# A change to a kernel

A Trainium2 kernel in raw Bass. Each change is traced through the code before it is run; then its result is given, and at the end why.

## The inputs

From the reference program:

~~~python
kernel_name = 'mk_dlrm_tower_d1_rec_r8_d5c9ba'
~~~

The reference program's inputs, by name, type and shape:

~~~text
dense_ctx: float32 [512, 16]
ids: int32 [512, 40]
tbl_0: float32 [1250, 32]
tbl_1: float32 [1250, 32]
tbl_2: float32 [12500, 32]
tbl_3: float32 [12500, 32]
tbl_4: float32 [1250, 32]
tbl_5: float32 [1000, 32]
tbl_6: float32 [12500, 32]
tbl_7: float32 [125000, 32]
tbl_8: float32 [1250, 32]
tbl_9: float32 [125000, 32]
tbl_10: float32 [1000, 32]
tbl_11: float32 [1000, 32]
tbl_12: float32 [1000, 32]
tbl_13: float32 [1000, 32]
tbl_14: float32 [12500, 32]
tbl_15: float32 [1000, 32]
tbl_16: float32 [125000, 32]
tbl_17: float32 [12500, 32]
tbl_18: float32 [12500, 32]
tbl_19: float32 [1000, 32]
tbl_20: float32 [125000, 32]
tbl_21: float32 [1250, 32]
tbl_22: float32 [125000, 32]
tbl_23: float32 [1000, 32]
tbl_24: float32 [1250, 32]
tbl_25: float32 [12500, 32]
tbl_26: float32 [1000, 32]
tbl_27: float32 [1250, 32]
tbl_28: float32 [125000, 32]
tbl_29: float32 [12500, 32]
tbl_30: float32 [12500, 32]
tbl_31: float32 [1250, 32]
tbl_32: float32 [1000, 32]
tbl_33: float32 [1250, 32]
tbl_34: float32 [1250, 32]
tbl_35: float32 [12500, 32]
tbl_36: float32 [1000, 32]
tbl_37: float32 [1250, 32]
tbl_38: float32 [12500, 32]
tbl_39: float32 [1000, 32]
W_top1: float32 [796, 512]
b_top1: float32 [512]
W_top2: float32 [512, 256]
b_top2: float32 [256]
W_top3: float32 [256, 1]
L0_rec_bilinear_matrices: float32 [780, 32, 32]
~~~

## The kernel

This version passes the check below.

~~~python
from contextlib import ExitStack
import numpy as np
import concourse.bass as bass
from concourse import mybir
F32 = mybir.dt.float32
F32R = mybir.dt.float32r
I32 = mybir.dt.int32
ALU = mybir.AluOpType
ACT = mybir.ActivationFunctionType
P = 128
D = 32
FB = P // D
B = 512
BT = B // P
F = 40
NK = F // FB
F_PAIRS = F * (F - 1) // 2
DENSE = 16
N1, N2 = 512, 256
M1, M2 = N1 // P, N2 // P
ROWS = [1250, 1250, 12500, 12500, 1250, 1000, 12500, 125000, 1250, 125000, 1000, 1000, 1000, 1000, 12500, 1000, 125000,
        12500, 12500, 1000, 125000, 1250, 125000, 1000, 1250, 12500, 1000, 1250, 125000, 12500, 12500, 1250, 1000, 1250,
        1250, 12500, 1000, 1250, 12500, 1000]
OH_BLOCKS = 2
OH_ROWS = 1000
OH_CHUNKS = 8
OH_P = OH_ROWS // OH_CHUNKS
OH_FIELDS = [f for f in range(F) if ROWS[f] == OH_ROWS][:FB * OH_BLOCKS]
ORDER = OH_FIELDS + [f for f in range(F) if f not in OH_FIELDS]
def tile_plan():
    tiles = []
    for k in range(NK):
        for s in range(FB):
            targets = list(range(k if s == 0 else k + 1))
            tiles += [(k, s, i) for i in (targets if s % 2 == 0 else targets[::-1])]
    return tiles
TILES = tile_plan()
NT = len(TILES)
NG = NT // 2
assert NT % 2 == 0
NBURST = -(-NT // FB)
BPC = D // FB
NC = -(-NBURST // BPC)
SLOTS = NK * (NK + 1) // 2
LAST_GROUP = {}
FIRST_TILE = {}
for _t, (_k, _s, _i) in enumerate(TILES):
    LAST_GROUP[_k, _s] = _t // 2
    FIRST_TILE.setdefault((_k, _s), _t)
E_RING, W_RING, WS_RING, PROD_RING, OH_RING = 4, 2, 5, 4, 8
XT_AFTER = {2: 0, 3: 1, 4: 4, 5: 6, 6: 8, 7: 9, 8: 8, 9: 8}
SEL_AFTER = {2: 2, 3: 3, 4: 6, 5: 8, 6: 10, 7: 11, 8: 10, 9: 10}
def step_plan():
    of_block = [[] for _ in range(NK)]
    for g in range(NG):
        of_block[TILES[2 * g + 1][0]].append(g)
    steps = []
    bursts = 0
    for k in range(NK):
        for step in ("transpose", "restack"):
            if (step, k) not in steps:
                steps.append((step, k))
        for n, g in enumerate(of_block[k]):
            steps.append(("group", g))
            while 2 * bursts + 1 <= g - 2:
                steps.append(("burst", bursts))
                bursts += 1
            if XT_AFTER.get(k + 1, NG) == n:
                steps.append(("transpose", k + 1))
            if SEL_AFTER.get(k + 1, NG) == n:
                steps.append(("restack", k + 1))
    steps += [("burst", m) for m in range(bursts, NBURST)]
    return steps
STEPS = step_plan()
def z_row(t, target):
    m = t // FB
    return P * (m // BPC) + D * (t % FB) + FB * (m % BPC) + target
def dlrm_tower(nc, ids, ids_t, tables, w_pairs, dense_t, w1, b1, w2, b2, w3, out):
    ctx = ExitStack()
    with ctx:
        def sb(name, shape, dt=F32):
            return ctx.enter_context(nc.sbuf_tensor(name, shape, dt))
        def sem(name):
            return ctx.enter_context(nc.semaphore(name))
        idx = sb("idx", [P, BT * F], I32)
        emb = sb("emb", [P, E_RING, BT, P])
        tbl_oh = sb("tbl_oh", [P, FB * OH_BLOCKS, OH_CHUNKS, D])
        ids_oh = sb("ids_oh", [P, FB, B], I32)
        ramp = sb("ramp", [P, OH_CHUNKS])
        hot = sb("hot", [P, OH_RING, B])
        x_part = sb("x_part", [P, 2, 2, B], F32R)
        sel = sb("sel", [P, 2, FB, P], F32R)
        xt = sb("xt", [P, NK, B])
        mov = sb("mov", [P, 2, FB, B], F32R)
        w_raw = sb("w_raw", [P, W_RING, NK * P])
        w_hi = sb("w_hi", [P, W_RING, NK * P], F32R)
        w_lo = sb("w_lo", [P, W_RING, NK * P], F32R)
        w_st = sb("w_st", [P, WS_RING, NK * P], F32R)
        prod = sb("prod", [P, PROD_RING, 2 * B])
        ones = sb("ones", [P, BPC * D])
        ident = sb("ident", [P, P])
        zt = sb("zt", [P, NC, B])
        dense_sb = sb("dense_sb", [DENSE, B])
        w1_sb = sb("w1_sb", [P, NC, N1])
        w1d_sb = sb("w1d_sb", [DENSE, N1])
        w2_sb = sb("w2_sb", [P, M1, N2])
        w3_sb = sb("w3_sb", [P, M2])
        b1_sb = sb("b1_sb", [P, M1])
        b2_sb = sb("b2_sb", [P, M2])
        h1 = prod[:, 0:2, :].rearrange("p r (h b) -> p (r h) b", b=B)
        h2 = prod[:, 2, :].rearrange("p (h b) -> p h b", b=B)
        y_sb = prod[0:1, 3, 0:B]
        ps_t = [ctx.enter_context(nc.psum_tensor(f"ps_t{n}", [P, 2 * B], F32)) for n in range(2)]
        ps_tr = [ctx.enter_context(nc.psum_tensor(f"ps_tr{n}", [P, B], F32)) for n in range(2)]
        ps_z = [ctx.enter_context(nc.psum_tensor(f"ps_z{n}", [P, B], F32)) for n in range(2)]
        ids_in = sem("ids_in")
        gathered = [sem(f"gathered{k}") for k in range(NK)]
        w_in = [sem(f"w_in{n}") for n in range(W_RING)]
        w_hi_made, w_lo_made = sem("w_hi_made"), sem("w_lo_made")
        restacked = [sem(f"restacked{n}") for n in range(WS_RING)]
        mlp_in = sem("mlp_in")
        ident_zero, ident_made = sem("ident_zero"), sem("ident_made")
        ones_zero, ones_made = sem("ones_zero"), sem("ones_made")
        sel_zero, sel_made, ramp_made = sem("sel_zero"), sem("sel_made"), sem("ramp_made")
        ids_oh_in = [sem(f"ids_oh_in{k}") for k in range(OH_BLOCKS)]
        tbl_in = [sem(f"tbl_in{k}") for k in range(OH_BLOCKS)]
        hot_made, hot_used = sem("hot_made"), sem("hot_used")
        x_hi_made, x_lo_made = sem("x_hi_made"), sem("x_lo_made")
        transposed = sem("transposed")
        moved = sem("moved")
        t_made = sem("t_made")
        multiplied = sem("multiplied")
        summed = sem("summed")
        z_moved = sem("z_moved")
        h1_made, h1_act, h1_dve = sem("h1_made"), sem("h1_act"), sem("h1_dve")
        h2_made, h2_act, h2_dve = sem("h2_made"), sem("h2_act"), sem("h2_dve")
        y_made, y_moved, y_out = sem("y_made"), sem("y_moved"), sem("y_out")
        block = ctx.enter_context(nc.Block())
        def slot0(k):
            return k * (k + 1) // 2
        @block.sync
        def _(sp):
            sp.dma_start(idx[:, :].rearrange("p (t f) -> p t f", t=BT),
                         ids.rearrange("(t p) f -> p t f", p=P)).then_inc(ids_in, 16)
            def load_weights(k):
                n = (k + 1) * P
                if k >= W_RING:
                    sp.wait_ge(w_hi_made, k - W_RING + 1)
                    sp.wait_ge(w_lo_made, k - W_RING + 1)
                sp.dma_start(w_raw[:, k % W_RING, 0:n],
                             w_pairs[:, slot0(k) * P:slot0(k) * P + n]).then_inc(w_in[k % W_RING], 16)
            for k in range(W_RING):
                load_weights(k)
                if k < OH_BLOCKS:
                    for s in range(FB):
                        sp.dma_start(tbl_oh[0:OH_P, FB * k + s, :, :],
                                     tables[ORDER[FB * k + s]].rearrange("(p c) d -> p c d", c=OH_CHUNKS)).then_inc(tbl_in[k], 16)
            for k in range(NK):
                n = (k + 1) * P
                for s in range(FB):
                    stage = FB * k + s
                    slot = stage % WS_RING
                    if s == 0:
                        sp.wait_ge(w_hi_made, k + 1)
                        sp.wait_ge(w_lo_made, k + 1)
                    if stage >= WS_RING:
                        before = divmod(stage - WS_RING, FB)
                        if before in LAST_GROUP:
                            sp.wait_ge(t_made, LAST_GROUP[before] + 1)
                        else:
                            sp.wait_ge(restacked[slot], 64)
                    for c in range(4):
                        part = w_hi if c < 2 else w_lo
                        sp.dma_start(w_st[c * D:(c + 1) * D, slot, 0:n].bitcast(F32),
                                     part[s * D:(s + 1) * D, k % W_RING, 0:n].bitcast(F32)).then_inc(restacked[slot], 16)
                if k + W_RING < NK:
                    load_weights(k + W_RING)
                if k == 0:
                    sp.dma_start(w1_sb[:, :, :], w1[0:NC * P, :].rearrange("(c p) n -> p c n", p=P)).then_inc(mlp_in, 16)
                    sp.dma_start(w1d_sb[:, :], w1[NC * P:NC * P + DENSE, :]).then_inc(mlp_in, 16)
                    sp.dma_start(dense_sb[:, :], dense_t).then_inc(mlp_in, 16)
                    sp.dma_start(w2_sb[:, :, :], w2.rearrange("(c p) n -> p c n", p=P)).then_inc(mlp_in, 16)
                    sp.dma_start(w3_sb[:, :], w3).then_inc(mlp_in, 16)
                    sp.dma_start(b1_sb[:, :], b1).then_inc(mlp_in, 16)
                    sp.dma_start(b2_sb[:, :], b2).then_inc(mlp_in, 16)
            sp.wait_ge(y_moved, 1)
            sp.dma_start(out.rearrange("b o -> o b"), y_sb[:, :]).then_inc(y_out, 16)
            sp.wait_ge(y_out, 16)
        MLP_LOADS = 7 * 16
        @block.gpsimd
        def _(pool):
            nc.gpsimd.memset(ident[:, :], 0.0).then_inc(ident_zero, 1)
            pool.wait_ge(ident_zero, 1)
            nc.gpsimd.affine_select(out=ident[:, :], in_=ident[:, :], compare_op=ALU.not_equal, fill=1.0,
                                    base=0, pattern=[[-1, P]], channel_multiplier=1).then_inc(ident_made, 1)
            nc.gpsimd.iota(ramp[:, :], pattern=[[1, OH_CHUNKS]], base=0, channel_multiplier=OH_CHUNKS,
                           allow_small_or_imprecise_dtypes=True).then_inc(ramp_made, 1)
            pool.wait_ge(ids_in, 16)
            for k in range(OH_BLOCKS, NK):
                if k >= OH_BLOCKS + E_RING:
                    pool.wait_ge(transposed, (FB + 1) * (k - E_RING) + 1)
                for u in range(FB):
                    field = ORDER[FB * k + u]
                    for t in range(BT):
                        at = t * F + field
                        nc.gpsimd.indirect_dma_start(
                            emb[:, k % E_RING, t, u * D:(u + 1) * D], None, tables[field],
                            bass.IndirectOffsetOnAxis(ap=idx[:, at:at + 1], axis=0)).then_inc(gathered[k], 16)
        GATHERED = FB * BT * 16
        @block.scalar
        def _(act):
            def split_weights(k):
                act.wait_ge(w_in[k % W_RING], 16 * (k // W_RING + 1))
                if k >= W_RING:
                    for stage in range(FB * (k - W_RING), FB * (k - W_RING + 1)):
                        act.wait_ge(restacked[stage % WS_RING], 64 * (stage // WS_RING + 1))
                n = (k + 1) * P
                nc.scalar.activation(w_hi[:, k % W_RING, 0:n], w_raw[:, k % W_RING, 0:n], ACT.Copy).then_inc(w_hi_made, 1)
            def load_ids(k):
                for s in range(FB):
                    at = ids_t[ORDER[FB * k + s]:ORDER[FB * k + s] + 1, :].broadcast_to([OH_P, B])
                    act.dma_start(ids_oh[0:OH_P, s, :], at).then_inc(ids_oh_in[k], 16)
            load_ids(0)
            for k in range(W_RING):
                split_weights(k)
            for what, k in STEPS:
                if what == "transpose":
                    if 1 <= k and k + 1 < NK:
                        split_weights(k + 1)
                    n = (FB + 1) * k
                    act.wait_ge(transposed, n + 1)
                    nc.scalar.activation(x_part[:, k % 2, 0, :], ps_tr[n % 2][:, :], ACT.Copy).then_inc(x_hi_made, 1)
                    nc.scalar.activation(xt[:, k, :], ps_tr[n % 2][:, :], ACT.Copy).then_inc(moved, 1)
                    if k + 1 < OH_BLOCKS:
                        act.wait_ge(hot_made, OH_CHUNKS * FB * (k + 1))
                        load_ids(k + 1)
                elif what == "restack":
                    for s in range(FB):
                        n = (FB + 1) * k + 1 + s
                        act.wait_ge(transposed, n + 1)
                        if (k - 2, s) in LAST_GROUP:
                            act.wait_ge(t_made, LAST_GROUP[k - 2, s] + 1)
                        nc.scalar.activation(mov[:, k % 2, s, :], ps_tr[n % 2][:, :], ACT.Copy).then_inc(moved, 1)
                elif what == "burst" and (k % BPC == BPC - 1 or k == NBURST - 1):
                    c = k // BPC
                    act.wait_ge(summed, k + 1)
                    nc.scalar.activation(zt[:, c, :], ps_z[c % 2][:, :], ACT.Copy).then_inc(z_moved, 1)
            act.wait_ge(mlp_in, MLP_LOADS)
            for m in range(0, M1, 2):
                act.wait_ge(h1_made, m + 1)
                nc.scalar.activation(h1[:, m, :], ps_t[m // 2][:, 0:B], ACT.Relu, bias=b1_sb[:, m:m + 1]).then_inc(h1_act, 1)
            act.wait_ge(h2_made, 1)
            nc.scalar.activation(h2[:, 0, :], ps_tr[0][:, :], ACT.Relu, bias=b2_sb[:, 0:1]).then_inc(h2_act, 1)
        @block.vector
        def _(dve):
            nc.vector.memset(ones[:, :], 0.0).then_inc(ones_zero, 1)
            dve.wait_ge(ones_zero, 1)
            nc.vector.memset(sel[:, :, :, :].bitcast(F32), 0.0).then_inc(sel_zero, 1)
            for g in range(FB):
                nc.vector.memset(ones[g * D:(g + 1) * D, g::D + FB], 1.0).then_inc(ones_made, 1)
            def split_weights(k):
                n = (k + 1) * P
                dve.wait_ge(w_hi_made, k + 1)
                if k >= W_RING:
                    for stage in range(FB * (k - W_RING), FB * (k - W_RING + 1)):
                        dve.wait_ge(restacked[stage % WS_RING], 64 * (stage // WS_RING + 1))
                nc.vector.tensor_tensor(w_lo[:, k % W_RING, 0:n], w_raw[:, k % W_RING, 0:n],
                                        w_hi[:, k % W_RING, 0:n].bitcast(F32), ALU.subtract).then_inc(w_lo_made, 1)
            dve.wait_ge(sel_zero, 1)
            dve.wait_ge(ident_made, 1)
            for part in range(2):
                for s in range(FB):
                    o = sel[:, part, s, :].rearrange("p (c a d) -> p c a d", c=2, a=2)[:, :, part, :]
                    nc.vector.tensor_copy(o, ident[:, s * D:(s + 1) * D].rearrange("p (c d) -> p c d", c=1)
                                          .broadcast_to([P, 2, D])).then_inc(sel_made, 1)
            for k in range(W_RING):
                split_weights(k)
            def one_hots(k):
                dve.wait_ge(ramp_made, 1)
                dve.wait_ge(ids_oh_in[k], FB * 16)
                for c in range(OH_CHUNKS):
                    for s in range(FB):
                        n = (k * OH_CHUNKS + c) * FB + s
                        if n >= OH_RING:
                            dve.wait_ge(hot_used, n - OH_RING + 1)
                        nc.vector.tensor_scalar(hot[0:OH_P, n % OH_RING, :], ids_oh[0:OH_P, s, :],
                                                ramp[0:OH_P, c:c + 1], None, ALU.is_equal).then_inc(hot_made, 1)
            for what, k in STEPS:
                if what == "transpose":
                    if k < OH_BLOCKS:
                        one_hots(k)
                    dve.wait_ge(x_hi_made, k + 1)
                    dve.wait_ge(moved, (FB + 1) * k + 1)
                    nc.vector.tensor_tensor(x_part[:, k % 2, 1, :], xt[:, k, :], x_part[:, k % 2, 0, :].bitcast(F32),
                                            ALU.subtract).then_inc(x_lo_made, 1)
                elif what == "restack":
                    if 1 <= k and k + 1 < NK:
                        split_weights(k + 1)
                elif what == "group":
                    g = k
                    (ka, _, ia), (kb, _, ib) = TILES[2 * g], TILES[2 * g + 1]
                    if g == 0 or kb != TILES[2 * g - 1][0]:
                        dve.wait_ge(moved, (FB + 1) * kb + 1)
                    dve.wait_ge(t_made, g + 1)
                    if g >= PROD_RING:
                        dve.wait_ge(summed, (g - PROD_RING) // 2 + 1)
                    t_in = ps_t[g % 2][:, :].rearrange("p (i b) -> p i b", i=2)
                    o = prod[:, g % PROD_RING, :].rearrange("p (i b) -> p i b", i=2)
                    if ia == ib:
                        x_in = xt[:, ia:ia + 1, :].broadcast_to([P, 2, B])
                    else:
                        x_in = xt[:, min(ia, ib):max(ia, ib) + 1, :]
                    nc.vector.tensor_tensor(o, t_in, x_in, ALU.mult).then_inc(multiplied, 1)
            dve.wait_ge(mlp_in, MLP_LOADS)
            for m in range(1, M1, 2):
                dve.wait_ge(h1_made, m + 1)
                nc.vector.tensor_scalar(h1[:, m, :], ps_t[m // 2][:, B:2 * B], b1_sb[:, m:m + 1], 0.0,
                                        ALU.add, ALU.max).then_inc(h1_dve, 1)
            dve.wait_ge(h2_made, 2)
            nc.vector.tensor_scalar(h2[:, 1, :], ps_tr[1][:, :], b2_sb[:, 1:2], 0.0,
                                    ALU.add, ALU.max).then_inc(h2_dve, 1)
            dve.wait_ge(y_made, 1)
            nc.vector.tensor_copy(y_sb[:, :], ps_z[0][0:1, :]).then_inc(y_moved, 1)
        @block.tensor
        def _(pe):
            pe.wait_ge(ident_made, 1)
            for what, k in STEPS:
                if what == "transpose":
                    n = (FB + 1) * k
                    if n >= 2:
                        pe.wait_ge(moved, n - 1)
                    if k < OH_BLOCKS:
                        pe.wait_ge(tbl_in[k], FB * 16)
                        for c in range(OH_CHUNKS):
                            for s in range(FB):
                                r = (k * OH_CHUNKS + c) * FB + s
                                pe.wait_ge(hot_made, r + 1)
                                last = nc.tensor.matmul(ps_tr[n % 2][s * D:(s + 1) * D, :], tbl_oh[0:OH_P, FB * k + s, c, :],
                                                        hot[0:OH_P, r % OH_RING, :], start=(c == 0), stop=(c == OH_CHUNKS - 1))
                                last.then_inc(hot_used, 1)
                        pe.wait_ge(hot_used, FB * OH_CHUNKS * (k + 1))
                        nc.tensor.nop().then_inc(transposed, 1)
                    else:
                        pe.wait_ge(gathered[k], GATHERED)
                        for t in range(BT):
                            last = nc.tensor.transpose(ps_tr[n % 2][:, t * P:(t + 1) * P], emb[:, k % E_RING, t, :], ident[:, :])
                        last.then_inc(transposed, 1)
                elif what == "restack":
                    pe.wait_ge(sel_made, 2 * FB)
                    pe.wait_ge(x_hi_made, k + 1)
                    pe.wait_ge(x_lo_made, k + 1)
                    for s in range(FB):
                        n = (FB + 1) * k + 1 + s
                        if n >= 2:
                            pe.wait_ge(moved, n - 1)
                        for part in range(2):
                            last = nc.tensor.matmul(ps_tr[n % 2][:, :], sel[:, part, s, :], x_part[:, k % 2, part, :],
                                                    start=(part == 0), stop=(part == 1))
                        last.then_inc(transposed, 1)
                elif what == "group":
                    g = k
                    if g >= 2:
                        pe.wait_ge(multiplied, g - 1)
                    (_, _, ia), (_, _, ib) = TILES[2 * g], TILES[2 * g + 1]
                    for t in (2 * g, 2 * g + 1):
                        kk, s, i = TILES[t]
                        stage = FB * kk + s
                        if t == FIRST_TILE[kk, s]:
                            pe.wait_ge(restacked[stage % WS_RING], 64 * (stage // WS_RING + 1))
                            pe.wait_ge(moved, (FB + 1) * kk + s + 2)
                        half = (t % 2) if ia <= ib else 1 - t % 2
                        last = nc.tensor.matmul(ps_t[g % 2][:, half * B:(half + 1) * B],
                                                w_st[:, stage % WS_RING, i * P:(i + 1) * P],
                                                mov[:, kk % 2, s, :], start=True, stop=True)
                    last.then_inc(t_made, 1)
                elif what == "burst":
                    m = k
                    if m == 0:
                        pe.wait_ge(ones_made, FB)
                    pe.wait_ge(multiplied, min(2 * m + 2, NG))
                    c, v = divmod(m, BPC)
                    if v == 0 and c >= 2:
                        pe.wait_ge(z_moved, c - 1)
                    for t in range(FB * m, min(FB * (m + 1), NT)):
                        q = t % FB
                        (_, _, ia), (_, _, ib) = TILES[t // 2 * 2], TILES[t // 2 * 2 + 1]
                        half = (t % 2) if ia <= ib else 1 - t % 2
                        last = nc.tensor.matmul(ps_z[c % 2][q * D:(q + 1) * D, :], ones[:, v * D:(v + 1) * D],
                                                prod[:, t // 2 % PROD_RING, half * B:(half + 1) * B],
                                                start=(v == 0), stop=(v == BPC - 1 or t + FB >= NT))
                    last.then_inc(summed, 1)
            pe.wait_ge(mlp_in, MLP_LOADS)
            pe.wait_ge(multiplied, NG)
            pe.wait_ge(z_moved, NC)
            for m in range(M1):
                o = ps_t[m // 2][:, (m % 2) * B:(m % 2 + 1) * B]
                nc.tensor.matmul(o, w1d_sb[:, m * P:(m + 1) * P], dense_sb[:, :], start=True, stop=False)
                for c in range(NC):
                    last = nc.tensor.matmul(o, w1_sb[:, c, m * P:(m + 1) * P], zt[:, c, :], start=False, stop=(c == NC - 1))
                last.then_inc(h1_made, 1)
            pe.wait_ge(moved, (FB + 1) * NK)
            pe.wait_ge(h1_act, M1 // 2)
            pe.wait_ge(h1_dve, M1 // 2)
            for m in range(M2):
                for c in range(M1):
                    last = nc.tensor.matmul(ps_tr[m][:, :], w2_sb[:, c, m * P:(m + 1) * P], h1[:, c, :],
                                            start=(c == 0), stop=(c == M1 - 1))
                last.then_inc(h2_made, 1)
            pe.wait_ge(h2_act, 1)
            pe.wait_ge(h2_dve, 1)
            for c in range(M2):
                last = nc.tensor.matmul(ps_z[0][0:1, :], w3_sb[:, c:c + 1], h2[:, c, :], start=(c == 0), stop=(c == M2 - 1))
            last.then_inc(y_made, 1)
def pair_index():
    i, j = np.triu_indices(F, k=1)
    at = np.zeros((F, F), np.int64)
    at[i, j] = np.arange(F_PAIRS)
    return at
def laid_out_weights(w):
    at = pair_index()
    o = np.zeros((FB, D, SLOTS, FB, D), w.dtype)
    for k in range(NK):
        for s in range(FB):
            src = ORDER[FB * k + s]
            for i in range(k + 1):
                for u in range(FB):
                    if FB * i + u < FB * k + s:
                        tgt = ORDER[FB * i + u]
                        m = w[at[tgt, src]].T if tgt < src else w[at[src, tgt]]
                        o[s, :, k * (k + 1) // 2 + i, u, :] = m
    return o.reshape(P, SLOTS * P)
def laid_out_w1(w1):
    at = pair_index()
    o = np.zeros((NC * P + DENSE, w1.shape[1]), w1.dtype)
    for t, (k, s, i) in enumerate(TILES):
        for u in range(FB):
            if FB * i + u < FB * k + s:
                a, b = sorted((ORDER[FB * i + u], ORDER[FB * k + s]))
                o[z_row(t, u)] = w1[at[a, b]]
    o[NC * P:] = w1[F_PAIRS:]
    return o
def kernel(**inputs):
    import concourse.bacc as bacc
    from concourse.bass_utils import run_bass_kernel_spmd
    a = {n: np.asarray(v) for n, v in inputs.items()}
    arrays = {
        "ids": a["ids"],
        "ids_t": np.ascontiguousarray(a["ids"].T),
        "w_pairs": laid_out_weights(a["L0_rec_bilinear_matrices"]),
        "dense_t": np.ascontiguousarray(a["dense_ctx"].T),
        "w1": laid_out_w1(a["W_top1"]),
        "b1": np.ascontiguousarray(a["b_top1"].reshape(M1, P).T),
        "w2": a["W_top2"],
        "b2": np.ascontiguousarray(a["b_top2"].reshape(M2, P).T),
        "w3": np.ascontiguousarray(a["W_top3"].reshape(M2, P).T),
    }
    for f in range(F):
        arrays[f"tbl_{f}"] = a[f"tbl_{f}"]
    nc = bacc.Bacc("TRN2", target_bir_lowering=False, num_devices=1)
    ap = {n: nc.dram_tensor(n, v.shape, mybir.dt.from_np(v.dtype), kind="ExternalInput").ap() for n, v in arrays.items()}
    out = nc.dram_tensor("y", (B, 1), F32, kind="ExternalOutput").ap()
    dlrm_tower(nc, ap["ids"], ap["ids_t"], [ap[f"tbl_{f}"] for f in range(F)], ap["w_pairs"], ap["dense_t"], ap["w1"], ap["b1"],
               ap["w2"], ap["b2"], ap["w3"], out)
    r = run_bass_kernel_spmd(nc, [arrays], core_ids=[0])
    return r.results[0]["y"]
~~~

## The check

Each version is built for the chip and then run in the instruction-level simulator with its race detector on. The run must end, and the outputs must be finite and agree with the reference within bounds. A version can fail by a data race, a semaphore race, a deadlock, NaN or inf, wrong values, a read of memory that it has not written, or a refusal by the build. The simulator fills memory that was never written with NaN and refuses most reads of bytes that still belong to an earlier tile. The race detector takes semaphore waits and drains, with what follows from them, as order. Queue order serves between TensorE's matmuls and transposes, except in the row-tile case below; on another engine it does not order a compute instruction's write after an earlier compute instruction's read, whatever the distance. It also counts as data races, when nothing orders them, two engines on one PSUM bank and 32-partition quadrant, reads included; two matmuls from different row tiles of one tiling mode into one bank and quadrant; and two Pool instructions in which different Q7 cores both read or both write the same 16 partitions, the cores being counted from each operand's start partition. A wait on an engine's compute instruction covers its earlier compute instructions. Most reads of SBUF or PSUM bytes last written under another tensor's name are refused, padding included.

## Change 1, to the kernel above

~~~diff
--- before.py
+++ after.py
@@ -21,12 +21,14 @@
 ROWS = [1250, 1250, 12500, 12500, 1250, 1000, 12500, 125000, 1250, 125000, 1000, 1000, 1000, 1000, 12500, 1000, 125000,
         12500, 12500, 1000, 125000, 1250, 125000, 1000, 1250, 12500, 1000, 1250, 125000, 12500, 12500, 1250, 1000, 1250,
         1250, 12500, 1000, 1250, 12500, 1000]
-OH_BLOCKS = 2
+OH_DVE, OH_ACT = 0, 2
+OH_BLOCKS = (OH_DVE, OH_ACT)
 OH_ROWS = 1000
 OH_CHUNKS = 8
 OH_P = OH_ROWS // OH_CHUNKS
-OH_FIELDS = [f for f in range(F) if ROWS[f] == OH_ROWS][:FB * OH_BLOCKS]
-ORDER = OH_FIELDS + [f for f in range(F) if f not in OH_FIELDS]
+OH_FIELDS = [f for f in range(F) if ROWS[f] == OH_ROWS][:FB * len(OH_BLOCKS)]
+OTHER_FIELDS = [f for f in range(F) if f not in OH_FIELDS]
+ORDER = OH_FIELDS[0:FB] + OTHER_FIELDS[0:FB] + OH_FIELDS[FB:] + OTHER_FIELDS[FB:]
 def tile_plan():
     tiles = []
     for k in range(NK):
@@ -47,24 +49,36 @@
 for _t, (_k, _s, _i) in enumerate(TILES):
     LAST_GROUP[_k, _s] = _t // 2
     FIRST_TILE.setdefault((_k, _s), _t)
-E_RING, W_RING, WS_RING, PROD_RING, OH_RING = 4, 2, 5, 4, 8
-XT_AFTER = {2: 0, 3: 1, 4: 4, 5: 6, 6: 8, 7: 9, 8: 8, 9: 8}
+E_RING, W_RING, WS_RING, PROD_RING, OH_RING = 4, 2, 5, 4, 2
+XT_AFTER = {2: 2, 3: 1, 4: 4, 5: 6, 6: 8, 7: 9, 8: 8, 9: 8}
 SEL_AFTER = {2: 2, 3: 3, 4: 6, 5: 8, 6: 10, 7: 11, 8: 10, 9: 10}
+HOT_BEFORE = {("transpose", 0): 3, ("restack", 0): 0, ("transpose", 1): 1, ("restack", 1): 0, ("transpose", 2): 4}
+EARLY = [((0, 1), 56, 5), ((2, 3), 88, 2)]
+LATE = (4, 5, 6)
 def step_plan():
     of_block = [[] for _ in range(NK)]
     for g in range(NG):
         of_block[TILES[2 * g + 1][0]].append(g)
+    early_after = {}
+    n = 0
+    for chunks, first, pitch in EARLY:
+        for j in range(len(chunks) * M1):
+            early_after.setdefault(first + pitch * j, []).append(n)
+            n += 1
     steps = []
     bursts = 0
     for k in range(NK):
         for step in ("transpose", "restack"):
             if (step, k) not in steps:
                 steps.append((step, k))
+        if k == 0:
+            steps.append(("transpose", 1))
         for n, g in enumerate(of_block[k]):
             steps.append(("group", g))
             while 2 * bursts + 1 <= g - 2:
                 steps.append(("burst", bursts))
                 bursts += 1
+            steps += [("layer 1", j) for j in early_after.get(g, [])]
             if XT_AFTER.get(k + 1, NG) == n:
                 steps.append(("transpose", k + 1))
             if SEL_AFTER.get(k + 1, NG) == n:
@@ -72,6 +86,10 @@
     steps += [("burst", m) for m in range(bursts, NBURST)]
     return steps
 STEPS = step_plan()
+EARLY_MM = [(M1 * e + m, m, c, c == chunks[0], c == chunks[-1])
+            for e, (chunks, _, _) in enumerate(EARLY) for m in range(M1) for c in chunks]
+FREE = FB * (NBURST - (NC - 1) * BPC)
+DENSE_AT = [(0, FREE, 0, D - FREE), (1, FREE, D - FREE, DENSE - (D - FREE))]
 def z_row(t, target):
     m = t // FB
     return P * (m // BPC) + D * (t % FB) + FB * (m % BPC) + target
@@ -84,10 +102,18 @@
             return ctx.enter_context(nc.semaphore(name))
         idx = sb("idx", [P, BT * F], I32)
         emb = sb("emb", [P, E_RING, BT, P])
-        tbl_oh = sb("tbl_oh", [P, FB * OH_BLOCKS, OH_CHUNKS, D])
-        ids_oh = sb("ids_oh", [P, FB, B], I32)
+        tbl_oh = sb("tbl_oh", [P, 2 * FB, OH_CHUNKS, D])
         ramp = sb("ramp", [P, OH_CHUNKS])
-        hot = sb("hot", [P, OH_RING, B])
+        neg_ramp = sb("neg_ramp", [P, OH_CHUNKS])
+        hot_dve = sb("hot_dve", [P, OH_RING, FB, B])
+        late_w = sb("late_w", [P, NC * N1 + M1 * N2])
+        late_z = sb("late_z", [P, (NC + M1) * B])
+        hot_act = late_w[:, 0:OH_RING * FB * B].rearrange("p (r f b) -> p r f b", r=OH_RING, f=FB)
+        w1_sb = late_w[:, 0:NC * N1].rearrange("p (c n) -> p c n", c=NC)
+        w2_sb = late_w[:, NC * N1:NC * N1 + M1 * N2].rearrange("p (c n) -> p c n", c=M1)
+        ids_oh = late_z[:, 0:2 * FB * B].bitcast(I32).rearrange("p (k f b) -> p k f b", k=2, f=FB)
+        zt = late_z[:, 0:NC * B].rearrange("p (c b) -> p c b", c=NC)
+        h1_part = late_z[:, NC * B:(NC + M1) * B].rearrange("p (m b) -> p m b", m=M1)
         x_part = sb("x_part", [P, 2, 2, B], F32R)
         sel = sb("sel", [P, 2, FB, P], F32R)
         xt = sb("xt", [P, NK, B])
@@ -99,11 +125,8 @@
         prod = sb("prod", [P, PROD_RING, 2 * B])
         ones = sb("ones", [P, BPC * D])
         ident = sb("ident", [P, P])
-        zt = sb("zt", [P, NC, B])
         dense_sb = sb("dense_sb", [DENSE, B])
-        w1_sb = sb("w1_sb", [P, NC, N1])
-        w1d_sb = sb("w1d_sb", [DENSE, N1])
-        w2_sb = sb("w2_sb", [P, M1, N2])
+        put_dense = sb("put_dense", [DENSE, 2, D])
         w3_sb = sb("w3_sb", [P, M2])
         b1_sb = sb("b1_sb", [P, M1])
         b2_sb = sb("b2_sb", [P, M2])
@@ -112,7 +135,8 @@
         y_sb = prod[0:1, 3, 0:B]
         ps_t = [ctx.enter_context(nc.psum_tensor(f"ps_t{n}", [P, 2 * B], F32)) for n in range(2)]
         ps_tr = [ctx.enter_context(nc.psum_tensor(f"ps_tr{n}", [P, B], F32)) for n in range(2)]
-        ps_z = [ctx.enter_context(nc.psum_tensor(f"ps_z{n}", [P, B], F32)) for n in range(2)]
+        ps_z = ctx.enter_context(nc.psum_tensor("ps_z", [P, B], F32))
+        ps_h = ctx.enter_context(nc.psum_tensor("ps_h", [P, B], F32))
         ids_in = sem("ids_in")
         gathered = [sem(f"gathered{k}") for k in range(NK)]
         w_in = [sem(f"w_in{n}") for n in range(W_RING)]
@@ -121,10 +145,16 @@
         mlp_in = sem("mlp_in")
         ident_zero, ident_made = sem("ident_zero"), sem("ident_made")
         ones_zero, ones_made = sem("ones_zero"), sem("ones_made")
-        sel_zero, sel_made, ramp_made = sem("sel_zero"), sem("sel_made"), sem("ramp_made")
-        ids_oh_in = [sem(f"ids_oh_in{k}") for k in range(OH_BLOCKS)]
-        tbl_in = [sem(f"tbl_in{k}") for k in range(OH_BLOCKS)]
-        hot_made, hot_used = sem("hot_made"), sem("hot_used")
+        sel_zero, sel_made = sem("sel_zero"), sem("sel_made")
+        ramp_made, neg_ramp_made = sem("ramp_made"), sem("neg_ramp_made")
+        ids_oh_in = [sem(f"ids_oh_in{j}") for j in range(2)]
+        tbl_in = [sem(f"tbl_in{j}") for j in range(2)]
+        hot_made = [sem("hot_made_dve"), sem("hot_made_act")]
+        hot_used = [sem("hot_used_dve"), sem("hot_used_act")]
+        distance_made = sem("distance_made")
+        put_zero, put_made = sem("put_zero"), sem("put_made")
+        h1_early, h1_kept = sem("h1_early"), sem("h1_kept")
+        h1_added = sem("h1_added")
         x_hi_made, x_lo_made = sem("x_hi_made"), sem("x_lo_made")
         transposed = sem("transposed")
         moved = sem("moved")
@@ -132,7 +162,7 @@
         multiplied = sem("multiplied")
         summed = sem("summed")
         z_moved = sem("z_moved")
-        h1_made, h1_act, h1_dve = sem("h1_made"), sem("h1_act"), sem("h1_dve")
+        h1_made, h1_act = sem("h1_made"), sem("h1_act")
         h2_made, h2_act, h2_dve = sem("h2_made"), sem("h2_act"), sem("h2_dve")
         y_made, y_moved, y_out = sem("y_made"), sem("y_moved"), sem("y_out")
         block = ctx.enter_context(nc.Block())
@@ -151,10 +181,9 @@
                              w_pairs[:, slot0(k) * P:slot0(k) * P + n]).then_inc(w_in[k % W_RING], 16)
             for k in range(W_RING):
                 load_weights(k)
-                if k < OH_BLOCKS:
-                    for s in range(FB):
-                        sp.dma_start(tbl_oh[0:OH_P, FB * k + s, :, :],
-                                     tables[ORDER[FB * k + s]].rearrange("(p c) d -> p c d", c=OH_CHUNKS)).then_inc(tbl_in[k], 16)
+                for s in range(FB):
+                    sp.dma_start(tbl_oh[0:OH_P, FB * k + s, :, :],
+                                 tables[OH_FIELDS[FB * k + s]].rearrange("(p c) d -> p c d", c=OH_CHUNKS)).then_inc(tbl_in[k], 16)
             for k in range(NK):
                 n = (k + 1) * P
                 for s in range(FB):
@@ -175,18 +204,19 @@
                                      part[s * D:(s + 1) * D, k % W_RING, 0:n].bitcast(F32)).then_inc(restacked[slot], 16)
                 if k + W_RING < NK:
                     load_weights(k + W_RING)
-                if k == 0:
-                    sp.dma_start(w1_sb[:, :, :], w1[0:NC * P, :].rearrange("(c p) n -> p c n", p=P)).then_inc(mlp_in, 16)
-                    sp.dma_start(w1d_sb[:, :], w1[NC * P:NC * P + DENSE, :]).then_inc(mlp_in, 16)
+                if k == 3:
+                    sp.wait_ge(transposed, (FB + 1) * OH_ACT + 1)
+                    sp.dma_start(w1_sb, w1.rearrange("(c p) n -> p c n", p=P)).then_inc(mlp_in, 16)
+                    sp.dma_start(w2_sb, w2.rearrange("(c p) n -> p c n", p=P)).then_inc(mlp_in, 16)
                     sp.dma_start(dense_sb[:, :], dense_t).then_inc(mlp_in, 16)
-                    sp.dma_start(w2_sb[:, :, :], w2.rearrange("(c p) n -> p c n", p=P)).then_inc(mlp_in, 16)
                     sp.dma_start(w3_sb[:, :], w3).then_inc(mlp_in, 16)
                     sp.dma_start(b1_sb[:, :], b1).then_inc(mlp_in, 16)
                     sp.dma_start(b2_sb[:, :], b2).then_inc(mlp_in, 16)
             sp.wait_ge(y_moved, 1)
-            sp.dma_start(out.rearrange("b o -> o b"), y_sb[:, :]).then_inc(y_out, 16)
+            sp.dma_start(out.rearrange("b o -> o b"), y_sb).then_inc(y_out, 16)
             sp.wait_ge(y_out, 16)
-        MLP_LOADS = 7 * 16
+        MLP_LOADS = 6 * 16
+        looked_up = [k for k in range(NK) if k not in OH_BLOCKS]
         @block.gpsimd
         def _(pool):
             nc.gpsimd.memset(ident[:, :], 0.0).then_inc(ident_zero, 1)
@@ -196,15 +226,15 @@
             nc.gpsimd.iota(ramp[:, :], pattern=[[1, OH_CHUNKS]], base=0, channel_multiplier=OH_CHUNKS,
                            allow_small_or_imprecise_dtypes=True).then_inc(ramp_made, 1)
             pool.wait_ge(ids_in, 16)
-            for k in range(OH_BLOCKS, NK):
-                if k >= OH_BLOCKS + E_RING:
-                    pool.wait_ge(transposed, (FB + 1) * (k - E_RING) + 1)
+            for n, k in enumerate(looked_up):
+                if n >= E_RING:
+                    pool.wait_ge(transposed, (FB + 1) * looked_up[n - E_RING] + 1)
                 for u in range(FB):
                     field = ORDER[FB * k + u]
                     for t in range(BT):
                         at = t * F + field
                         nc.gpsimd.indirect_dma_start(
-                            emb[:, k % E_RING, t, u * D:(u + 1) * D], None, tables[field],
+                            emb[:, n % E_RING, t, u * D:(u + 1) * D], None, tables[field],
                             bass.IndirectOffsetOnAxis(ap=idx[:, at:at + 1], axis=0)).then_inc(gathered[k], 16)
         GATHERED = FB * BT * 16
         @block.scalar
@@ -216,14 +246,27 @@
                         act.wait_ge(restacked[stage % WS_RING], 64 * (stage // WS_RING + 1))
                 n = (k + 1) * P
                 nc.scalar.activation(w_hi[:, k % W_RING, 0:n], w_raw[:, k % W_RING, 0:n], ACT.Copy).then_inc(w_hi_made, 1)
-            def load_ids(k):
+            for j in range(2):
                 for s in range(FB):
-                    at = ids_t[ORDER[FB * k + s]:ORDER[FB * k + s] + 1, :].broadcast_to([OH_P, B])
-                    act.dma_start(ids_oh[0:OH_P, s, :], at).then_inc(ids_oh_in[k], 16)
-            load_ids(0)
+                    f = OH_FIELDS[FB * j + s]
+                    act.dma_start(ids_oh[0:OH_P, j, s, :], ids_t[f:f + 1, :].broadcast_to([OH_P, B])).then_inc(ids_oh_in[j], 16)
+            def one_hot(c):
+                if c == 0:
+                    act.wait_ge(neg_ramp_made, 1)
+                    act.wait_ge(ids_oh_in[1], FB * 16)
+                if c >= OH_RING:
+                    act.wait_ge(hot_used[1], c - OH_RING + 1)
+                o = hot_act[0:OH_P, c % OH_RING, :, :]
+                nc.scalar.activation(o, ids_oh[0:OH_P, 1, :, :], ACT.Abs, bias=neg_ramp[0:OH_P, c:c + 1]).then_inc(distance_made, 1)
+                act.wait_ge(distance_made, c + 1)
+                nc.scalar.activation(o, o, ACT.Relu, bias=1.0, scale=-1.0).then_inc(hot_made[1], 1)
             for k in range(W_RING):
                 split_weights(k)
+            hots = 0
             for what, k in STEPS:
+                for _ in range(HOT_BEFORE.get((what, k), 0)):
+                    one_hot(hots)
+                    hots += 1
                 if what == "transpose":
                     if 1 <= k and k + 1 < NK:
                         split_weights(k + 1)
@@ -231,9 +274,6 @@
                     act.wait_ge(transposed, n + 1)
                     nc.scalar.activation(x_part[:, k % 2, 0, :], ps_tr[n % 2][:, :], ACT.Copy).then_inc(x_hi_made, 1)
                     nc.scalar.activation(xt[:, k, :], ps_tr[n % 2][:, :], ACT.Copy).then_inc(moved, 1)
-                    if k + 1 < OH_BLOCKS:
-                        act.wait_ge(hot_made, OH_CHUNKS * FB * (k + 1))
-                        load_ids(k + 1)
                 elif what == "restack":
                     for s in range(FB):
                         n = (FB + 1) * k + 1 + s
@@ -244,11 +284,15 @@
                 elif what == "burst" and (k % BPC == BPC - 1 or k == NBURST - 1):
                     c = k // BPC
                     act.wait_ge(summed, k + 1)
-                    nc.scalar.activation(zt[:, c, :], ps_z[c % 2][:, :], ACT.Copy).then_inc(z_moved, 1)
-            act.wait_ge(mlp_in, MLP_LOADS)
-            for m in range(0, M1, 2):
-                act.wait_ge(h1_made, m + 1)
-                nc.scalar.activation(h1[:, m, :], ps_t[m // 2][:, 0:B], ACT.Relu, bias=b1_sb[:, m:m + 1]).then_inc(h1_act, 1)
+                    nc.scalar.activation(zt[:, c, :], ps_z[:, :], ACT.Copy).then_inc(z_moved, 1)
+                elif what == "layer 1" and EARLY_MM[k][4] and EARLY_MM[k][0] < M1:
+                    unit = EARLY_MM[k][0]
+                    act.wait_ge(mlp_in, MLP_LOADS)
+                    act.wait_ge(h1_early, unit + 1)
+                    nc.scalar.activation(h1_part[:, unit, :], ps_h[:, :], ACT.Identity, bias=b1_sb[:, unit:unit + 1]).then_inc(h1_kept, 1)
+            for m in range(M1):
+                act.wait_ge(h1_added, m + 1)
+                nc.scalar.activation(h1[:, m, :], h1_part[:, m, :], ACT.Relu).then_inc(h1_act, 1)
             act.wait_ge(h2_made, 1)
             nc.scalar.activation(h2[:, 0, :], ps_tr[0][:, :], ACT.Relu, bias=b2_sb[:, 0:1]).then_inc(h2_act, 1)
         @block.vector
@@ -256,6 +300,7 @@
             nc.vector.memset(ones[:, :], 0.0).then_inc(ones_zero, 1)
             dve.wait_ge(ones_zero, 1)
             nc.vector.memset(sel[:, :, :, :].bitcast(F32), 0.0).then_inc(sel_zero, 1)
+            nc.vector.memset(put_dense[:, :, :], 0.0).then_inc(put_zero, 1)
             for g in range(FB):
                 nc.vector.memset(ones[g * D:(g + 1) * D, g::D + FB], 1.0).then_inc(ones_made, 1)
             def split_weights(k):
@@ -266,8 +311,13 @@
                         dve.wait_ge(restacked[stage % WS_RING], 64 * (stage // WS_RING + 1))
                 nc.vector.tensor_tensor(w_lo[:, k % W_RING, 0:n], w_raw[:, k % W_RING, 0:n],
                                         w_hi[:, k % W_RING, 0:n].bitcast(F32), ALU.subtract).then_inc(w_lo_made, 1)
+            dve.wait_ge(ramp_made, 1)
+            nc.vector.tensor_scalar(neg_ramp[:, :], ramp[:, :], -1.0, None, ALU.mult).then_inc(neg_ramp_made, 1)
+            dve.wait_ge(put_zero, 1)
             dve.wait_ge(sel_zero, 1)
             dve.wait_ge(ident_made, 1)
+            for q, row, first, n in DENSE_AT:
+                nc.vector.tensor_copy(put_dense[:, q, row:row + n], ident[0:DENSE, first:first + n]).then_inc(put_made, 1)
             for part in range(2):
                 for s in range(FB):
                     o = sel[:, part, s, :].rearrange("p (c a d) -> p c a d", c=2, a=2)[:, :, part, :]
@@ -275,20 +325,17 @@
                                           .broadcast_to([P, 2, D])).then_inc(sel_made, 1)
             for k in range(W_RING):
                 split_weights(k)
-            def one_hots(k):
-                dve.wait_ge(ramp_made, 1)
-                dve.wait_ge(ids_oh_in[k], FB * 16)
+            def one_hots():
+                dve.wait_ge(ids_oh_in[0], FB * 16)
                 for c in range(OH_CHUNKS):
-                    for s in range(FB):
-                        n = (k * OH_CHUNKS + c) * FB + s
-                        if n >= OH_RING:
-                            dve.wait_ge(hot_used, n - OH_RING + 1)
-                        nc.vector.tensor_scalar(hot[0:OH_P, n % OH_RING, :], ids_oh[0:OH_P, s, :],
-                                                ramp[0:OH_P, c:c + 1], None, ALU.is_equal).then_inc(hot_made, 1)
+                    if c >= OH_RING:
+                        dve.wait_ge(hot_used[0], c - OH_RING + 1)
+                    nc.vector.tensor_scalar(hot_dve[0:OH_P, c % OH_RING, :, :], ids_oh[0:OH_P, 0, :, :],
+                                            ramp[0:OH_P, c:c + 1], None, ALU.is_equal).then_inc(hot_made[0], 1)
             for what, k in STEPS:
                 if what == "transpose":
-                    if k < OH_BLOCKS:
-                        one_hots(k)
+                    if k == OH_DVE:
+                        one_hots()
                     dve.wait_ge(x_hi_made, k + 1)
                     dve.wait_ge(moved, (FB + 1) * k + 1)
                     nc.vector.tensor_tensor(x_part[:, k % 2, 1, :], xt[:, k, :], x_part[:, k % 2, 0, :].bitcast(F32),
@@ -311,16 +358,22 @@
                     else:
                         x_in = xt[:, min(ia, ib):max(ia, ib) + 1, :]
                     nc.vector.tensor_tensor(o, t_in, x_in, ALU.mult).then_inc(multiplied, 1)
+                elif what == "layer 1" and EARLY_MM[k][4] and EARLY_MM[k][0] >= M1:
+                    unit, m = EARLY_MM[k][:2]
+                    dve.wait_ge(h1_early, unit + 1)
+                    dve.wait_ge(h1_kept, unit + 1 - M1)
+                    nc.vector.tensor_tensor(h1_part[:, m, :], ps_h[:, :], h1_part[:, m, :], ALU.add).then_inc(h1_kept, 1)
+            dve.wait_ge(h1_kept, M1 * len(EARLY))
+            for m in range(M1):
+                dve.wait_ge(h1_made, m + 1)
+                nc.vector.tensor_tensor(h1_part[:, m, :], ps_t[m // 2][:, m % 2 * B:(m % 2 + 1) * B], h1_part[:, m, :],
+                                        ALU.add).then_inc(h1_added, 1)
             dve.wait_ge(mlp_in, MLP_LOADS)
-            for m in range(1, M1, 2):
-                dve.wait_ge(h1_made, m + 1)
-                nc.vector.tensor_scalar(h1[:, m, :], ps_t[m // 2][:, B:2 * B], b1_sb[:, m:m + 1], 0.0,
-                                        ALU.add, ALU.max).then_inc(h1_dve, 1)
             dve.wait_ge(h2_made, 2)
             nc.vector.tensor_scalar(h2[:, 1, :], ps_tr[1][:, :], b2_sb[:, 1:2], 0.0,
                                     ALU.add, ALU.max).then_inc(h2_dve, 1)
             dve.wait_ge(y_made, 1)
-            nc.vector.tensor_copy(y_sb[:, :], ps_z[0][0:1, :]).then_inc(y_moved, 1)
+            nc.vector.tensor_copy(y_sb, ps_z[0:1, :]).then_inc(y_moved, 1)
         @block.tensor
         def _(pe):
             pe.wait_ge(ident_made, 1)
@@ -329,21 +382,20 @@
                     n = (FB + 1) * k
                     if n >= 2:
                         pe.wait_ge(moved, n - 1)
-                    if k < OH_BLOCKS:
-                        pe.wait_ge(tbl_in[k], FB * 16)
+                    if k in OH_BLOCKS:
+                        j = OH_BLOCKS.index(k)
+                        hot = (hot_dve, hot_act)[j]
+                        pe.wait_ge(tbl_in[j], FB * 16)
                         for c in range(OH_CHUNKS):
+                            pe.wait_ge(hot_made[j], c + 1)
                             for s in range(FB):
-                                r = (k * OH_CHUNKS + c) * FB + s
-                                pe.wait_ge(hot_made, r + 1)
-                                last = nc.tensor.matmul(ps_tr[n % 2][s * D:(s + 1) * D, :], tbl_oh[0:OH_P, FB * k + s, c, :],
-                                                        hot[0:OH_P, r % OH_RING, :], start=(c == 0), stop=(c == OH_CHUNKS - 1))
-                                last.then_inc(hot_used, 1)
-                        pe.wait_ge(hot_used, FB * OH_CHUNKS * (k + 1))
-                        nc.tensor.nop().then_inc(transposed, 1)
+                                last = nc.tensor.matmul(ps_tr[n % 2][s * D:(s + 1) * D, :], tbl_oh[0:OH_P, FB * j + s, c, :],
+                                                        hot[0:OH_P, c % OH_RING, s, :], start=(c == 0), stop=(c == OH_CHUNKS - 1))
+                            last.then_inc(hot_used[j] if c < OH_CHUNKS - 1 else transposed, 1)
                     else:
                         pe.wait_ge(gathered[k], GATHERED)
                         for t in range(BT):
-                            last = nc.tensor.transpose(ps_tr[n % 2][:, t * P:(t + 1) * P], emb[:, k % E_RING, t, :], ident[:, :])
+                            last = nc.tensor.transpose(ps_tr[n % 2][:, t * P:(t + 1) * P], emb[:, looked_up.index(k) % E_RING, t, :], ident[:, :])
                         last.then_inc(transposed, 1)
                 elif what == "restack":
                     pe.wait_ge(sel_made, 2 * FB)
@@ -379,28 +431,43 @@
                         pe.wait_ge(ones_made, FB)
                     pe.wait_ge(multiplied, min(2 * m + 2, NG))
                     c, v = divmod(m, BPC)
-                    if v == 0 and c >= 2:
-                        pe.wait_ge(z_moved, c - 1)
+                    if v == 0 and c >= 1:
+                        pe.wait_ge(z_moved, c)
+                    if v == 0 and c == NC - 1:
+                        pe.wait_ge(put_made, len(DENSE_AT))
+                        pe.wait_ge(mlp_in, MLP_LOADS)
+                        for q, _, _, _ in DENSE_AT:
+                            nc.tensor.matmul(ps_z[q * D:(q + 1) * D, :], put_dense[:, q, :], dense_sb[:, :], start=True, stop=False)
                     for t in range(FB * m, min(FB * (m + 1), NT)):
                         q = t % FB
                         (_, _, ia), (_, _, ib) = TILES[t // 2 * 2], TILES[t // 2 * 2 + 1]
                         half = (t % 2) if ia <= ib else 1 - t % 2
-                        last = nc.tensor.matmul(ps_z[c % 2][q * D:(q + 1) * D, :], ones[:, v * D:(v + 1) * D],
+                        first = v == 0 and not (c == NC - 1 and q < len(DENSE_AT))
+                        last = nc.tensor.matmul(ps_z[q * D:(q + 1) * D, :], ones[:, v * D:(v + 1) * D],
                                                 prod[:, t // 2 % PROD_RING, half * B:(half + 1) * B],
-                                                start=(v == 0), stop=(v == BPC - 1 or t + FB >= NT))
+                                                start=first, stop=(v == BPC - 1 or t + FB >= NT))
                     last.then_inc(summed, 1)
+                elif what == "layer 1":
+                    unit, m, c, first, is_last = EARLY_MM[k]
+                    if first:
+                        pe.wait_ge(mlp_in, MLP_LOADS)
+                        pe.wait_ge(z_moved, c + 2)
+                        if unit >= 1:
+                            pe.wait_ge(h1_kept, unit)
+                    last = nc.tensor.matmul(ps_h[:, :], w1_sb[:, c, m * P:(m + 1) * P], zt[:, c, :], start=first, stop=is_last)
+                    if is_last:
+                        last.then_inc(h1_early, 1)
             pe.wait_ge(mlp_in, MLP_LOADS)
             pe.wait_ge(multiplied, NG)
-            pe.wait_ge(z_moved, NC)
-            for m in range(M1):
-                o = ps_t[m // 2][:, (m % 2) * B:(m % 2 + 1) * B]
-                nc.tensor.matmul(o, w1d_sb[:, m * P:(m + 1) * P], dense_sb[:, :], start=True, stop=False)
-                for c in range(NC):
-                    last = nc.tensor.matmul(o, w1_sb[:, c, m * P:(m + 1) * P], zt[:, c, :], start=False, stop=(c == NC - 1))
-                last.then_inc(h1_made, 1)
+            for c in LATE:
+                pe.wait_ge(z_moved, c + 1)
+                for m in range(M1):
+                    last = nc.tensor.matmul(ps_t[m // 2][:, m % 2 * B:(m % 2 + 1) * B], w1_sb[:, c, m * P:(m + 1) * P], zt[:, c, :],
+                                            start=(c == LATE[0]), stop=(c == LATE[-1]))
+                    if c == LATE[-1]:
+                        last.then_inc(h1_made, 1)
             pe.wait_ge(moved, (FB + 1) * NK)
-            pe.wait_ge(h1_act, M1 // 2)
-            pe.wait_ge(h1_dve, M1 // 2)
+            pe.wait_ge(h1_act, M1)
             for m in range(M2):
                 for c in range(M1):
                     last = nc.tensor.matmul(ps_tr[m][:, :], w2_sb[:, c, m * P:(m + 1) * P], h1[:, c, :],
@@ -409,7 +476,7 @@
             pe.wait_ge(h2_act, 1)
             pe.wait_ge(h2_dve, 1)
             for c in range(M2):
-                last = nc.tensor.matmul(ps_z[0][0:1, :], w3_sb[:, c:c + 1], h2[:, c, :], start=(c == 0), stop=(c == M2 - 1))
+                last = nc.tensor.matmul(ps_z[0:1, :], w3_sb[:, c:c + 1], h2[:, c, :], start=(c == 0), stop=(c == M2 - 1))
             last.then_inc(y_made, 1)
 def pair_index():
     i, j = np.triu_indices(F, k=1)
@@ -431,13 +498,15 @@
     return o.reshape(P, SLOTS * P)
 def laid_out_w1(w1):
     at = pair_index()
-    o = np.zeros((NC * P + DENSE, w1.shape[1]), w1.dtype)
+    o = np.zeros((NC * P, w1.shape[1]), w1.dtype)
     for t, (k, s, i) in enumerate(TILES):
         for u in range(FB):
             if FB * i + u < FB * k + s:
                 a, b = sorted((ORDER[FB * i + u], ORDER[FB * k + s]))
                 o[z_row(t, u)] = w1[at[a, b]]
-    o[NC * P:] = w1[F_PAIRS:]
+    for q, row, first, n in DENSE_AT:
+        at_row = (NC - 1) * P + q * D + row
+        o[at_row:at_row + n] = w1[F_PAIRS + first:F_PAIRS + first + n]
     return o
 def kernel(**inputs):
     import concourse.bacc as bacc
~~~

### Trace

1. The diff in order.
- Constants: one-hot blocks become `(0, 2)`, one built on VectorE and one on ScalarE. `OH_RING` drops from 8 to 2 and now counts whole chunks. `XT_AFTER[2]` moves from 0 to 2. `HOT_BEFORE`, `EARLY` and `LATE` are new.
- `step_plan`: `("transpose", 1)` is hoisted, and "layer 1" steps are added.
- `EARLY_MM`, `FREE` and `DENSE_AT` are new.
- Buffers: `late_w` holds `hot_act`, then `w1_sb` and `w2_sb`. `late_z` holds `ids_oh`, then `zt` and `h1_part`. `ps_z` shrinks to one bank and `ps_h` is added.
- Semaphores: `hot_made` and `hot_used` become pairs. `distance_made`, `put_made`, `h1_early`, `h1_kept` and `h1_added` are new, and `h1_dve` goes.
- Sync: MLP loads move to k == 3, behind a wait on `transposed`.
- Pool: the emb slot goes by position in `looked_up`.
- ScalarE: one-hots are made by Abs and Relu, and h1 is kept in parts.
- VectorE: `neg_ramp`, `put_dense`, and adds into `h1_part`.
- TensorE: one-hot loop, dense rows placed into `ps_z`, early and late layer 1.
- Host: `laid_out_w1` puts the dense rows in the last chunk.

2. Sizes. NT = sum of 4k + 3 for k = 0..9 = 210, NG = 105, NBURST = 53, BPC = 8, NC = 7. Removed per partition: zt 14 KiB, w1 14, w1d 2, w2 4, ids_oh 8, hot 16, in all 58 KiB. Added: hot_dve 16, late_w 18, late_z 22, and under 0.5 for the rest. The total does not grow. `hot_act` needs 2*4*512 = 4096 words of the 4608 in `late_w`, so it fits. PSUM: 4 + 2 + 1 + 1 = 8 banks, the full 16 KiB.

3. Dense placement. FREE = 4*(53 - 48) = 20, so `DENSE_AT` = (0, 20, 0, 12), (1, 20, 12, 4). Pair rows of chunk 6 use at most 4*4 + 3 = 19 in each quadrant, so rows 20..31 of quadrant 0 and 20..23 of quadrant 1 are free. Does the first burst of chunk 6 wipe the dense rows? For q < 2, `first` is False, so it accumulates onto the dense matmul, which started the quadrant and wrote all its columns. The host rows agree with this placement.

4. One `ps_z` bank: may burst 8c overwrite a chunk not yet copied out? `pe.wait_ge(z_moved, c)` holds it until chunk c - 1 is copied, and that copy waits on `summed`. This closes.

5. Aliases. May the w1 load overwrite `hot_act` while TensorE reads it? Sync first waits `transposed` >= 5*2 + 1 = 11. Transposes and restacks raise it in order of n, and n = 10 is block 2's final one-hot matmul. The Trainium skill states that matmuls complete in program order, so the earlier reads are covered. The zt writes over `ids_oh` come at burst 7, after ScalarE's own Abs instructions were waited for by `distance_made`, and after VectorE's chunk reads were followed by TensorE, `transposed` and ScalarE's waits. Nothing remains open there.

6. Operands of the ScalarE one-hots. The Abs takes int32 `ids_oh` from SBUF with `neg_ramp` as a [P, 1] bias. `neg_ramp` is written by VectorE after `ramp_made` and awaited through `neg_ramp_made`. The Relu works in place on `o` after `act.wait_ge(distance_made, c + 1)`. For integer distance d it gives max(0, 1 - d), which is 1 or 0. No illegal operand appears.

7. The ScalarE order around these one-hots, run by hand. After `split_weights` 0 and 1 the loop meets STEPS[0] = ("transpose", 0). `HOT_BEFORE` gives 3, so `one_hot(0)`, `one_hot(1)` and `one_hot(2)` come before anything else of that step. For c = 0 and 1 there is no ring wait. For c = 2, `if c >= OH_RING:` is true and the line is `act.wait_ge(hot_used[1], 1)`.
Question: who raises `hot_used[1]`, and can it happen by then? The only increment is `last.then_inc(hot_used[j] if c < OH_CHUNKS - 1 else transposed, 1)` with j = 1, so `OH_BLOCKS.index(k)` = 1, k = 2. TensorE reaches ("transpose", 2) only in block 1, after its third group.

8. Can TensorE get there without ScalarE? Its STEPS start with transpose 0, restack 0, transpose 1, groups of block 0, restack 1. Transpose 0 needs `tbl_in[0]` and `hot_made[0]`. VectorE supplies the latter, and recycles its ring of 2 through `hot_used[0]` raised by the same TensorE loop, so that part completes and `transposed` becomes 1. Restack 0 then runs `pe.wait_ge(x_hi_made, 1)`. The sole source of `x_hi_made` is ScalarE's Copy into `x_part` under "transpose" 0, which stands after the `HOT_BEFORE` loop. ScalarE is parked on `hot_used[1]` >= 1 while the value is 0. TensorE is parked on `x_hi_made` >= 1 while the value is 0. VectorE follows into `dve.wait_ge(x_hi_made, 1)`. The cycle has no exit on any schedule, since each queue runs its waits in program order.

9. Is the count of 3 perhaps taken elsewhere? `hots` starts at 0 before the loop, and `HOT_BEFORE.get(("transpose", 0), 0)` is 3 on the first trip. The counts total 3 + 0 + 1 + 0 + 4 = 8, as needed, but a ring of two allows only c = 0 and 1 before block 2's matmuls. Even later, at ("transpose", 1), ScalarE would again depend on those matmuls.

10. Early layer 1, for completeness. The first set has 8 steps at groups 56, 61, ..., 86, 91 and the second 8 at 88, 90, ..., 102. Step 7, which ends unit 3, lands after group 91. Step 8, which opens unit 4, lands after group 88 and runs `pe.wait_ge(h1_kept, 4)`. Only units 0 to 2 are kept by then, since unit 3 needs step 7 from the same TensorE queue. That is a second self-block, which would come later.

11. Weighing. The first fault met is the wait cycle in steps 7 and 8, at the very start and certain. Step 10 gives another stall of the same kind, also certain but later. No race, unwritten read or refusal was found ahead of them. The forecast is that the run stops with ScalarE waiting on `hot_used_act` and TensorE on `x_hi_made`.

Verdict before the run: it deadlocks (chance of passing: 2 in 100).

### Result

The version deadlocked.

~~~text
DeadlockException: Deadlock detected!
simulate(): machine quiescent with 15 timeline(s) still parked — deadlock:
  Core 0: ACT waits for PE, PE waits for ACT.
  Core 0: ACT is stuck at I-732 (Activation, kernel.py:260): hot_used_act (Sem136) is 0 and must be >= 1. PE I-1562 (Matmult, kernel.py:392) would add 1, but comes 47 instructions after I-1495, where PE is s
~~~

## Trying a fix

Step 7 found it: ScalarE (I-732) waits on `hot_used_act` at 0, needing 1, for `one_hot(2)`, while step 8's `x_hi_made` cycle holds TensorE. `HOT_BEFORE` must keep pre-block-2 one-hots within `OH_RING`; a larger ring overruns `late_w`. Step 10's misordered `EARLY` sets are mended too.

~~~diff
--- before.py
+++ after.py
@@ -53,6 +53,6 @@
 XT_AFTER = {2: 2, 3: 1, 4: 4, 5: 6, 6: 8, 7: 9, 8: 8, 9: 8}
 SEL_AFTER = {2: 2, 3: 3, 4: 6, 5: 8, 6: 10, 7: 11, 8: 10, 9: 10}
-HOT_BEFORE = {("transpose", 0): 3, ("restack", 0): 0, ("transpose", 1): 1, ("restack", 1): 0, ("transpose", 2): 4}
-EARLY = [((0, 1), 56, 5), ((2, 3), 88, 2)]
+HOT_BEFORE = {("transpose", 0): 1, ("restack", 0): 0, ("transpose", 1): 1, ("restack", 1): 0, ("transpose", 2): 6}
+EARLY = [((0, 1), 56, 4), ((2, 3), 88, 2)]
 LATE = (4, 5, 6)
 def step_plan():
~~~

The counts still total 8, with only chunks 0 and 1 ahead of block 2. The other six sit at its transpose, where TensorE frees slots without needing a later ScalarE step. The first early set now ends after group 84, before 88 opens unit 4, and the last step stays at 102. No buffer grows. The remaining risk is a race in the shared `late_w` or `late_z` that the deadlock hid; the waits traced there appear sufficient. Chance of passing: 86 in 100.

The patched version passed the check.

The run confirms that both edits together remove the deadlock and that no race, unwritten read or wrong value was hidden behind it (not run on a chip). The patch cures the fault. It gives up two early one-hots: two instead of four stand ahead of block 2's transpose, and six of the eight now stand at it, where TensorE and ScalarE share two slots. The `EARLY` edit was not tested alone.

## Why change 1 failed

Each queue runs its waits in order, so a wait can be met only if its increment needs nothing that the same queue issues later. For a ring, the producer's queue may hold at most as many fills as the ring has slots ahead of a step that the first consumer needs. The rule comes from the code. Before the change, VectorE built all one-hots inside the "transpose" step in which TensorE used them, with eight slots, and ScalarE filled none of them.

`EARLY` broke the same rule inside TensorE's own queue: a step may not wait for a unit whose last matmul stands later in that queue.

By the Trainium skill's page on debugging hangs, an unsatisfiable set of semaphore waits is a cause of a hang, so a chip would hang as well (not run).

The trace in hindsight. The forecast was right. Steps 7 and 8 decided it, and they hold.

Step 10's second stall is real in the code but was never run, since the first cycle ended the simulation and the patched version mended both. There the first early set ends after group 84 and the second starts after group 88.

To carry over. When a ring producer on an in-order engine is moved ahead of other work, trace each wait for a freed slot: check that the consumer's increment does not itself need something the same engine issues later.
